# A change to a kernel

A Trainium2 kernel in raw Bass. Each change is traced through the code before it is run; then its result is given, and at the end why.

## The inputs

From the reference program:

~~~python
kernel_name = 'mk_prb_d1_jaxref_r8_9b9305'
~~~

The reference program's inputs, by name, type and shape:

~~~text
L0_attn_X: float32 [2, 1024, 256]
L0_attn_W_in: float32 [768, 256]
L0_attn_b_in: float32 [768]
L0_attn_W_out: float32 [256, 256]
L0_attn_b_out: float32 [256]
L0_ffn_gate_w: float32 [64, 256]
L0_ffn_gate_up_proj: float32 [64, 256, 192]
L0_ffn_down_proj: float32 [64, 96, 256]
L0_ffn_shared_gate_w: float32 [192, 256]
L0_ffn_shared_up_w: float32 [192, 256]
L0_ffn_shared_down_w: float32 [256, 192]
~~~

## The kernel

This version passes the check below. Parts that the changes do not touch are left out, as marked.

~~~python
from contextlib import ExitStack
import concourse.bass as bass
from concourse import mybir
F32 = mybir.dt.float32
F32R = mybir.dt.float32r
U32 = mybir.dt.uint32
I32 = mybir.dt.int32
ALU = mybir.AluOpType
ACT = mybir.ActivationFunctionType
AX_X = mybir.AxisListType.X
P = 128
D = 256
KD = D // P
T = 2048
NT = T // P
NG = 4
TG = NT // NG
GT = TG * P
SEQ_TILES = NT // 2
ROT = D // 2
E = 64
TOPK = 6
CAP = 64
I = 96
SI = 2 * I
NP = E // 2
NW = 3
ROW = D + E
SUMROWS = T + CAP
QKV = 3 * D
SH0 = QKV
WCOLS = SH0 + 2 * SI
EPS = 1e-5
LOWEST = -87.3
PADDED = 1.0
CHOSEN = 2.0
EARLY_T = 12
POOL_T = 6
SLOTS_T = 7
WARM_UP = 44
PART = 2
B_CHUNK = (0, 1)
B_CHUNK6 = (0, 1, 4, 5, 6, 7)
B_LOGITS = (2, 3)
B_SLOTS = 3
B_GXT = 0
B_H = 1
B_EO = (2, 3)
B_QK = (4, 5)
B_V = 6
B_A = 7
B_SH = (4, 5, 6)
B_SHD = 7
B_QT = (4, 5)
B_OUT = (6, 7)
FILL = [[] for _ in range(NP)]
for _t in range(EARLY_T, NT):
    FILL[_t - EARLY_T] += [("qkv", _t)]
_at = NT - EARLY_T
FILL[_at + 2] += [("scale", 0)]
FILL[_at + 5] += [("scale", 1)]
for _g in range(NG):
    for _b in range(3):
        FILL[_at + 4 * _g + _b] += [("up", _g, _b)]
    FILL[_at + 4 * _g + 3] += [("hid", _g)]
    FILL[_at + 4 * _g + 4] += [("split", _g)]
    _i = _at + 4 * _g + (6 if _g < NG - 1 else 5)
    FILL[_i] += [("down", 2 * _g)]
    FILL[_i + 1] += [("down", 2 * _g + 1)]
_at += 4 * NG + 2
for _t in range(NT):
    FILL[_t] += [("rotq", _t)]
    FILL[_at + _t * (NP - _at) // NT] += [("qt", _t)]
def build(nc, X, W_in, b_in, W_out, b_out, gate_w, gate_up, down, sh_gate, sh_up, sh_down,
          cos_t, sin_t, out, rows, sums):
    x_d = X.rearrange("b s d -> (b s) d").rearrange("(n p) d -> p n d", p=P)
    out_d = out.rearrange("b s d -> (b s) d").rearrange("(n p) d -> p n d", p=P)
    rows_d = rows.rearrange("(n p) c -> p n c", p=P)
    order = [("norm", 0), ("gate", 0), ("x", 0), ("x", 1), ("norm", 1), ("x", 2), ("x", 3), ("logits", 0)]
    order += [("norm", 2), ("x", 4), ("x", 5), ("logits", 1), ("x", 6), ("x", 7), ("exp", 0), ("logits", 2)]
    order += [("w", 0), ("logits", 3), ("exp", 1), ("w", 1), ("w", 2), ("exp", 2), ("bias", 0), ("w", 3), ("exp", 3)]
    order += [("w", 4), ("key", 0), ("key", 1), ("qkv", 0), ("qkv", 1), ("sd", 0), ("wo", 0)]
    order += [("qkv", t) for t in range(2, SLOTS_T)] + [("slots", 0)] + [("qkv", t) for t in range(SLOTS_T, EARLY_T)]
    chunks = [c for c in order if c[0] in ("gate", "x", "w", "key", "sd", "wo")]
    number = {c: n for n, c in enumerate(chunks)}
    before_qkv = [c for c in order[:order.index(("qkv", 0))] if c in number]
    bank_of = {c: B_CHUNK6[n % 6] if c in before_qkv else B_CHUNK[n % 2] for n, c in enumerate(chunks)}
    freed = {c: max([m + 1 for m, d in enumerate(chunks[:n]) if bank_of[d] == bank_of[c]], default=0)
             for n, c in enumerate(chunks)}
    def lows(n):
        return sum(c[0] in ("gate", "x") for c in chunks[:n])
    with ExitStack() as ctx:
        def sb(name, shape, dt=F32):
            return ctx.enter_context(nc.sbuf_tensor(name, shape, dt))
        def sem(name):
            return ctx.enter_context(nc.semaphore(name))
        x = sb("x", [P, NT, D])
        scores = sb("scores", [P, NT, E])
        xT_hi = sb("xT_hi", [P, KD, T], F32R)
        xT_lo = sb("xT_lo", [P, KD, T], F32R)
        w_raw = sb("w_raw", [P, 12, D])
        sd_raw = sb("sd_raw", [P, KD, SI])
        wT_hi = sb("wT_hi", [P, KD, WCOLS], F32R)
        wT_lo = sb("wT_lo", [P, KD, WCOLS], F32R)
        gateT = sb("gateT", [P, KD, 2 * E], F32R)
        lg = sb("lg", [P, 2, TG, E])
        woT = sb("woT", [P, KD, D])
        woA = sb("woA", [P, 2, KD, D])
        woA_hi = sb("woA_hi", [P, 2, KD, D], F32R)
        woA_lo = sb("woA_lo", [P, 2, KD, D], F32R)
        sdT_hi = sb("sdT_hi", [P, 2, D], F32R)
        sdT_lo = sb("sdT_lo", [P, 2, D], F32R)
        ident = sb("ident", [P, P])
        ones = sb("ones", [P, P], F32R)
        bias_hl = sb("bias_hl", [P, QKV + D], F32R)
        cos = sb("cos", [P, SEQ_TILES, ROT])
        sin = sb("sin", [P, SEQ_TILES, ROT])
        stats = sb("stats", [P, NT, 6])
        mv = sb("mv", [P, NT, 2])
        var = sb("var", [P, NT])
        rstd = sb("rstd", [P, NT])
        nmr = sb("nmr", [P, NT])
        minus_half = sb("minus_half", [P, TG])
        kconst_i = sb("kconst_i", [P, NT], I32)
        kconst = sb("kconst", [P, NT])
        cpart_i = sb("cpart_i", [P, 1], I32)
        cpart = sb("cpart", [P, 1])
        base = sb("base", [P, 1])
        best = sb("best", [P, NT, 8])
        best_sh = sb("best_sh", [P, TG, 8])
        shifted = sb("shifted", [P, 2, TG, E + 2])
        marked = sb("marked", [P, TG, E + 2])
        expo = sb("expo", [P, 2, TG, E])
        esum = sb("esum", [P, NT])
        einv = sb("einv", [P, NT])
        cand = sb("cand", [P, CAP])
        other = sb("other", [E, CAP])
        slots = sb("slots", [E, 2, CAP])
        keyc = sb("keyc", [P, NP])
        tokf = sb("tokf", [P, NP])
        padc = sb("padc", [P, NP])
        from_row = sb("from_row", [P, NP], U32)
        to_row = sb("to_row", [P, NP], U32)
        q = sb("q", [P, NT, D])
        k = sb("k", [P, 3, D])
        v = sb("v", [P, 3, D])
        ksq = sb("ksq", [P, D])
        rot_q = sb("rot_q", [P, 2, ROT])
        rot_k = sb("rot_k", [P, 2, ROT])
        kv = sb("kv", [P, POOL_T, D])
        ss = sb("ss", [P, NT])
        ssm = sb("ssm", [P, NT])
        rnorm = sb("rnorm", [P, NT])
        acol = sb("acol", [P, 4])
        sh_sg = sb("sh_sg", [P, 2, GT])
        sh_hid = sb("sh_hid", [P, 2, GT])
        sh_hi = sb("sh_hi", [P, 2, GT], F32R)
        sh_lo = sb("sh_lo", [P, GT], F32R)
        sh_hi1 = sb("sh_hi1", [P, GT], F32R)
        qT_hi = sb("qT_hi", [P, 2, KD, P], F32R)
        qT_lo = sb("qT_lo", [P, 2, KD, P], F32R)
        gu = sb("gu", [P, NW, 2, KD, 2 * I])
        dn = sb("dn", [I, NW, 2, D])
        gx = sb("gx", [P, 4, ROW])
        gxT = sb("gxT", [P, 2, KD, P])
        sg = sb("sg", [P, I])
        hid = sb("hid", [P, I])
# ... lines 168 to 178 left out
        ps = ctx.enter_context(nc.psum_tensor("ps", [P, 8, 512], F32))
# ... lines 180 to 258 left out
        def tiles(g):
            return range(TG * g, TG * g + TG)
        def logits(t):
            j = t % TG
            return ps[:, B_LOGITS[t // TG % 2], 2 * E * j:2 * E * j + 2 * E]
        def w_cols(n):
            return slice(2 * P * n, min(2 * P * n + 2 * P, WCOLS))
        def rotate(eng, done, a, tmp, c, s):
            pairs = a[:, 0:ROT].rearrange("p (h two) -> p h two", two=2)
            done(eng.tensor_tensor(tmp[:, 0, :], a[:, 0:ROT], c, ALU.mult))
            done(eng.tensor_tensor(tmp[:, 1, :].rearrange("p (h two) -> p h two", two=2), pairs[:, :, ::-1],
                                   s.rearrange("p (h two) -> p h two", two=2), ALU.mult))
            return eng.tensor_tensor(a[:, 0:ROT], tmp[:, 0, :], tmp[:, 1, :], ALU.add)
        def tables(t):
            return cos[:, t % SEQ_TILES, :], sin[:, t % SEQ_TILES, :]
        def rotate_k(eng, done, t):
            eng.wait_ge(qkv_copied, t + 1)
            done(rotate(eng, done, k[:, t % 3, :], rot_k, *tables(t)))
            if t >= POOL_T:
                eng.wait_ge(a_ok, t - POOL_T + 1)
            eng.tensor_tensor(kv[:, t % POOL_T, :], k[:, t % 3, :], v[:, t % 3, :], ALU.mult).then_inc(kv_ok, 1)
        @block.sync
        def _(sp):
# ... lines 282 to 288 left out
            def weights(i):
                if i >= NW:
                    sp.wait_ge(up_ok, i - NW + 1)
                sp.dma_start(gu[:, i % NW, :, :, :],
                             gate_up[2 * i:2 * i + 2].rearrange("e (p k) n -> p e k n", k=KD)).then_inc(gu_in[i % NW], 16)
                if i >= NW:
                    sp.wait_ge(down_ok, i - NW + 1)
                sp.dma_start(dn[:, i % NW, :, :], down[2 * i:2 * i + 2].rearrange("e i d -> i e d")).then_inc(dn_in[i % NW], 16)
            sums_p = sums.rearrange("(p n) d -> p n d", p=P)
            share = 2 * SUMROWS // P // 3
            for g in range(NG):
                sp.wait_ge(xn_ok, TG * g + TG)
                sp.dma_start(rows_d[:, TG * g:TG * g + TG, 0:D], xn[:, TG * g:TG * g + TG, :]).then_inc(xn_out[g], 16)
                if g == 0:
                    sp.dma_start(cos[:, :, :], cos_t.rearrange("(n p) d -> p n d", p=P)).then_inc(table_in, 16)
                    sp.dma_start(sin[:, :, :], sin_t.rearrange("(n p) d -> p n d", p=P)).then_inc(table_in, 16)
                elif g == 1:
                    sp.dma_start(w_raw[:, 8, :], sh_gate[0:P, :]).then_inc(sh_in, 16)
                    sp.dma_start(w_raw[0:SI - P, 9, :], sh_gate[P:SI, :]).then_inc(sh_in, 16)
                    sp.dma_start(w_raw[SI - P:P, 9, :], sh_up[P:SI, :]).then_inc(sh_in, 16)
                    sp.dma_start(w_raw[:, 10, :], sh_up[0:P, :]).then_inc(sh_in, 16)
                elif g == 2:
                    sp.dma_start(sd_raw[:, :, :], sh_down.rearrange("(n p) i -> p n i", p=P)).then_inc(sd_in, 16)
                    sp.dma_start(w_raw[:, 6:8, :], W_out.rearrange("(n p) d -> p n d", p=P)).then_inc(wout_in, 16)
            for n in range(NG):
                sp.wait_ge(scores_ok, n + 1)
                sp.dma_start(rows_d[:, TG * n:TG * n + TG, D:ROW], scores[:, TG * n:TG * n + TG, :]).then_inc(scores_out, 16)
            weights(0)
            weights(1)
            weights(2)
            sp.wait_ge(vconst_ok, 1)
            for n in range(3):
                sp.dma_start(sums_p[:, share * n:share * n + share, :],
                             zeros[:, None, :].to_broadcast([P, share, D])).then_inc(zero_out, 16)
            for i in range(NW, NP):
                weights(i)
            sp.wait_ge(scattered, 16 * NP)
            sp.wait_ge(qt_ok, NT)
            sums_d = sums.rearrange("(s r) d -> s r d", s=2)
            for n in range(NT // PART):
                part = slice(PART * P * n, PART * P * n + PART * P)
                sp.dma_start(q[:, PART * n:PART * n + PART, :],
                             sums_d[0, part, :].rearrange("(n p) d -> p n d", p=P)).then_inc(sum_in[n], 16)
                if n >= 4:
                    sp.wait_ge(total_ok, n - 3)
                sp.dma_start(w_raw[:, PART * (n % 4):PART * (n % 4) + PART, :],
                             sums_d[1, part, :].rearrange("(n p) d -> p n d", p=P)).then_inc(sum_in[n], 16)
            sp.wait_ge(out_done, 16 * NT // PART)
        @block.gpsimd
        def _(pool):
            steps = [0]
            def done(ins):
                steps[0] += 1
                ins.then_inc(gstep, 1)
                pool.wait_ge(gstep, steps[0])
            done(pool.memset(ident[:, :], 0.0))
            pool.affine_select(out=ident[:, :], in_=ident[:, :], compare_op=ALU.not_equal, fill=1.0, base=0,
                               pattern=[[-1, P]], channel_multiplier=1).then_inc(ident_ok, 1)
            pool.wait_ge(ident_ok, 1)
            done(pool.memset(minus_half[:, :], -0.5))
            done(pool.memset(base[0:P // 2, :], float(T)))
            done(pool.memset(base[P // 2:P, :], float(T + SUMROWS)))
            done(pool.iota(kconst_i[:, :], pattern=[[-P, NT]], base=T, channel_multiplier=-1))
            done(pool.iota(cpart_i[0:P // 2, :], pattern=[[0, 1]], base=0, channel_multiplier=1))
            pool.iota(cpart_i[P // 2:P, :], pattern=[[0, 1]], base=0, channel_multiplier=1).then_inc(iota_ok, 1)
            pool.wait_ge(iota_ok, 1)
            def rstds(g):
                pool.wait_ge(var_ok, g + 1)
                s = slice(TG * g, TG * g + TG)
                pool.tensor_tensor(rstd[:, s], var[:, s], minus_half[:, :], ALU.pow).then_inc(rstd_ok, 1)
            def residual(g):
                pool.wait_ge(xn_ok, TG * g + TG)
                s = slice(TG * g, TG * g + TG)
                pool.tensor_tensor(x[:, s, :], x[:, s, :], xn[:, s, :], ALU.add).then_inc(resid_ok, 1)
            def group_scores(g):
                pool.wait_ge(exp_ok, TG * g + TG)
                pool.wait_ge(einv_ok, g + 1)
                s = slice(TG * g, TG * g + TG)
                pool.tensor_tensor(scores[:, s, :], expo[:, g % 2, :, :],
                                   einv[:, s].unsqueeze(2).to_broadcast([P, TG, E]), ALU.mult).then_inc(scores_ok, 1)
            def weight_low(n, c):
                pool.wait_ge(hi_ok, number[c] + 1)
                stage = w_stage[:, n % 2, :]
                if c[0] == "w":
                    cols = w_cols(c[1])
                    m = cols.stop - cols.start
                    pool.tensor_tensor(wT_lo[:, :, cols], stage[:, 0:KD * m].rearrange("p (k m) -> p k m", k=KD),
                                       wT_hi[:, :, cols].bitcast(F32), ALU.subtract).then_inc(wlo_ok, 1)
                else:
                    st = stage.rearrange("p (k m) -> p k m", k=2)
                    done(pool.tensor_tensor(sdT_lo[:, 0, :], st[:, 0, :], sdT_hi[:, 0, :].bitcast(F32), ALU.subtract))
                    pool.tensor_tensor(sdT_lo[0:SI - P, 1, :], st[0:SI - P, 1, :],
                                       sdT_hi[0:SI - P, 1, :].bitcast(F32), ALU.subtract).then_inc(wlo_ok, 1)
            def inverse_norms(t, n):
                pool.wait_ge(qkv_copied, t + n)
                done(pool.tensor_scalar(ssm[:, t:t + n], ss[:, t:t + n], 1e-24, None, ALU.max))
                pool.tensor_tensor(rnorm[:, t:t + n], ssm[:, t:t + n], minus_half[:, 0:1].to_broadcast([P, n]),
                                   ALU.pow).then_inc(rnorm_ok, n)
            n_low = 0
            for g in range(NG):
                rstds(g)
            for c in order:
                if c[0] == "x" and c[1] % 2:
                    residual(c[1] // 2)
                elif c[0] == "exp":
                    group_scores(c[1])
                elif c[0] in ("w", "sd"):
                    weight_low(n_low, c)
                    n_low += 1
                elif c[0] == "bias":
                    pool.wait_ge(wlo_ok, n_low)
                    pool.wait_ge(scores_ok, 3)
                    pool.wait_ge(bias_hi_ok, 2)
                    pool.tensor_tensor(bias_hl[32:33, :], bias[32:33, :], bias_top[32:33, :],
                                       ALU.subtract).then_inc(bias_ok, 1)
                    pool.wait_ge(bias_ok, 1)
                elif c[0] == "qkv":
                    if c[1] == 0:
                        pool.wait_ge(table_in, 32)
                    if c[1] < POOL_T:
                        rotate_k(pool, done, c[1])
                        if c[1] == POOL_T - 1:
                            inverse_norms(0, POOL_T)
            def gather(i):
                if i >= 4:
                    pool.wait_ge(gtr_ok, i - 3)
                    pool.wait_ge(wsl_ok, 2 * (i - 3))
                pool.indirect_dma_start(gx[:, i % 4, :], None, rows[:, :],
                                        bass.IndirectOffsetOnAxis(ap=from_row[:, i:i + 1], axis=0),
                                        bounds_check=T - 1, oob_is_err=False).then_inc(gx_in[i % 4], 16)
            pool.wait_ge(index_ok, 1)
            for g in range(NG):
                pool.wait_ge(xn_out[g], 16)
            pool.wait_ge(scores_out, 16 * NG)
            for i in range(4):
                gather(i)
            for t in range(POOL_T, EARLY_T, 2):
                inverse_norms(t, 2)
            gather(4)
            gather(5)
            pool.wait_ge(zero_out, 48)
            for i in range(NP):
                if i + 6 < NP:
                    gather(i + 6)
                for f in FILL[i - 1] if i else []:
                    if f[0] == "qkv":
                        inverse_norms(f[1], 1)
                pool.wait_ge(eo_ok, i + 1)
                if i:
                    pool.wait_ge(scattered, 16 * i)
                pool.indirect_dma_start(sums[:, :], bass.IndirectOffsetOnAxis(ap=to_row[:, i:i + 1], axis=0),
                                        eo[:, i % 4, :], None, bounds_check=2 * SUMROWS - 1, oob_is_err=True,
                                        compute_op=ALU.add).then_inc(scattered, 16)
            pool.wait_ge(scattered, 16 * NP)
        @block.scalar
        def _(act):
            def qkv_copy(t):
                act.wait_ge(qkv_ok, t + 1)
                bank = ps[:, B_QK[t % 2], :]
                act.wait_ge(xn_out[t // TG], 16)
                act.wait_ge(resid_ok, t // TG + 1)
                act.activation(q[:, t, :], bank[:, 0:D], ACT.Copy)
                if t >= 3:
                    act.wait_ge(kv_ok, t - 2)
                act.activation(k[:, t % 3, :], bank[:, D:2 * D], ACT.Copy)
                act.activation(v[:, t % 3, :], ps[:, B_V, 0:D], ACT.Copy).then_inc(v_copied, 1)
                if t:
                    act.wait_ge(qkv_copied, t)
                act.activation(ksq[:, :], bank[:, D:2 * D], ACT.Square,
                               accum_out=ss[:, t:t + 1]).then_inc(qkv_copied, 1)
            n_low = 0
            for c in order:
                if c[0] in ("gate", "x", "w", "key", "sd", "wo"):
                    n = number[c]
                    bank = ps[:, bank_of[c], :]
                    act.wait_ge(chunk_ok, n + 1)
                if c[0] == "norm":
                    act.wait_ge(nmr_ok, c[1] + 1)
                    for t in tiles(c[1]):
                        act.activation(xn[:, t, :], x[:, t, :], ACT.Identity, bias=nmr[:, t:t + 1],
                                       scale=rstd[:, t:t + 1]).then_inc(xn_ok, 1)
                elif c[0] == "gate":
                    act.activation(gateT[:, :, 0:E], bank[:, 0:KD * E].rearrange("p (k e) -> p k e", k=KD),
                                   ACT.Copy).then_inc(hi_ok, 1)
                elif c[0] == "x":
                    g, kd = c[1] // 2, c[1] % 2
                    act.activation(xT_hi[:, kd, GT * g:GT * g + GT], bank, ACT.Copy).then_inc(hi_ok, 1)
                elif c[0] == "w":
                    cols = w_cols(c[1])
                    m = cols.stop - cols.start
                    if n_low >= 2:
                        act.wait_ge(wlo_ok, n_low - 1)
                    act.activation(w_stage[:, n_low % 2, 0:KD * m], bank[:, 0:KD * m], ACT.Copy)
                    act.activation(wT_hi[:, :, cols], bank[:, 0:KD * m].rearrange("p (k m) -> p k m", k=KD),
                                   ACT.Copy).then_inc(hi_ok, 1)
                    n_low += 1
                elif c[0] == "bias":
                    act.wait_ge(bias_in, 64)
                    act.wait_ge(vconst_ok, 2)
                    act.activation(bias_hl[0:1, :], bias[0:1, :], ACT.Copy).then_inc(bias_hi_ok, 1)
                    act.activation(bias_top[32:33, :].bitcast(F32R), bias[32:33, :], ACT.Copy).then_inc(bias_hi_ok, 1)
                elif c[0] == "sd":
                    act.wait_ge(wlo_ok, n_low - 1)
                    b2 = bank.rearrange("p (k m) -> p k m", k=2)
                    st = w_stage[:, n_low % 2, :].rearrange("p (k m) -> p k m", k=2)
                    act.activation(st[:, 0, :], b2[:, 0, :], ACT.Copy)
                    act.activation(st[0:SI - P, 1, :], b2[0:SI - P, 1, :], ACT.Copy)
                    act.activation(sdT_hi[:, 0, :], b2[:, 0, :], ACT.Copy)
                    act.activation(sdT_hi[SI - P:P, 1, :], b2[0:SI - P, 1, :], ACT.Copy)
                    act.activation(sdT_hi[0:SI - P, 1, :], b2[0:SI - P, 1, :], ACT.Copy).then_inc(hi_ok, 1)
                    act.wait_ge(bias_ok, 1)
                    act.wait_ge(vconst_ok, 3)
                    for row in (0, 32):
                        act.activation(sdT_lo[SI - P + row:SI - P + row + 1, 1, :], bias_hl[row:row + 1, QKV:QKV + D],
                                       ACT.Copy).then_inc(sdb_ok, 1)
                    n_low += 1
                elif c[0] == "wo":
                    act.activation(woT[:, :, :], bank.rearrange("p (k m) -> p k m", k=KD), ACT.Copy).then_inc(hi_ok, 1)
                elif c[0] == "key":
                    act.activation(keyT[:, 4 * P * c[1]:4 * P * c[1] + 4 * P], bank, ACT.Copy).then_inc(hi_ok, 1)
                elif c[0] == "exp":
                    g = c[1]
                    if g >= 2:
                        act.wait_ge(scores_ok, g - 1)
                    for j in range(TG):
                        t = TG * g + j
                        act.wait_ge(shifted_ok, t + 1)
                        act.activation(expo[:, g % 2, j, :], shifted[:, g % 2, j, 0:E], ACT.Exp,
                                       accum_out=esum[:, t:t + 1]).then_inc(exp_ok, 1)
                elif c[0] == "qkv":
                    qkv_copy(c[1])
            def gxT_copy(i):
                act.wait_ge(gtr_ok, i + 1)
                if i >= 2:
                    act.wait_ge(up_ok, i - 1)
                act.activation(gxT[:, i % 2, :, :], ps[:, B_GXT, 0:D].rearrange("p (k c) -> p k c", k=KD),
                               ACT.Copy).then_inc(gxT_ok, 1)
            def silu(i):
                act.wait_ge(up_ok, i + 1)
                if i:
                    act.wait_ge(hid_ok, i)
                act.activation(sg[:, :], ps[:, B_H, 0:I], ACT.Silu).then_inc(sg_ok, 1)
            gxT_copy(0)
            silu(0)
            gxT_copy(1)
            for i in range(NP):
                act.wait_ge(ht_ok, i + 1)
                if i + 2 < NP:
                    gxT_copy(i + 2)
                if i:
                    act.wait_ge(down_ok, i)
                act.activation(hidT[:, :], ps[0:I, B_GXT, D:D + P], ACT.Copy).then_inc(hidT_ok, 1)
                if i + 1 < NP:
                    silu(i + 1)
                for f in FILL[i]:
                    if f[0] == "qkv":
                        qkv_copy(f[1])
                    elif f[0] == "hid":
                        g = f[1]
                        act.wait_ge(shup_ok, 3 * g + 3)
                        if g:
                            act.wait_ge(shid_ok, 2 * g)
                        act.activation(sh_sg[:, 0, :], ps[:, B_SH[0], :], ACT.Silu).then_inc(silu_ok, 1)
                        act.activation(sh_sg[0:SI - P, 1, :], ps[0:SI - P, B_SH[1], :], ACT.Silu).then_inc(silu_ok, 1)
                    elif f[0] == "split":
                        g = f[1]
                        act.wait_ge(shid_ok, 2 * g + 1)
                        if g:
# ... lines 557 to 572 left out
        def passes(hi_a, lo_a, hi_b, lo_b):
            return ((hi_a, hi_b), (hi_a, lo_b), (lo_a, hi_b))
# ... lines 575 to 664 left out
            def gx_transposes(i):
                pe.wait_ge(gx_in[i % 4], 16 * (i // 4 + 1))
                if i:
                    pe.wait_ge(gxT_ok, i)
                if i >= 3:
                    pe.wait_ge(hidT_ok, i - 2)
                for kd in range(KD):
                    tr = pe.transpose(ps[:, B_GXT, 0:D][:, P * kd:P * kd + P], gx[:, i % 4, kd:D:KD], ident[:, :])
                tr.then_inc(gtr_ok, 1)
            def shared_up(g, b):
                if b == 0 and g == 0:
                    pe.wait_ge(qkv_copied, NT)
                elif b == 0:
                    pe.wait_ge(shid_ok, 2 * g)
                cols = slice(SH0 + P * b, SH0 + P * b + P)
                mms = [(w[:, kd, cols], xx[:, kd, GT * g:GT * g + GT])
                       for kd in range(KD) for w, xx in passes(wT_hi, wT_lo, xT_hi, xT_lo)]
                for m, (a, r) in enumerate(mms):
                    mm = pe.matmul(ps[:, B_SH[b], :], a, r, start=(m == 0), stop=(m == len(mms) - 1))
                mm.then_inc(shup_ok, 1)
# ... lines 685 to 703 left out
            def q_transposes(t):
                pe.wait_ge(qrot_ok, t + 1)
                pe.wait_ge(shid_ok, 2 * NG)
                if t >= 2:
                    pe.wait_ge(qhi_ok, t - 1)
                    pe.wait_ge(qlo_ok, t - 1)
                for kd in range(KD):
                    tr = pe.transpose(ps[:, B_QT[t % 2], 0:D][:, P * kd:P * kd + P], q[:, t, P * kd:P * kd + P], ident[:, :])
                tr.then_inc(qt_ok, 1)
# ... lines 713 to 727 left out
            def up(i):
                pe.wait_ge(gxT_ok, i + 1)
                pe.wait_ge(gu_in[i % NW], 16 * (i // NW + 1))
                if i:
                    pe.wait_ge(hid_ok, i)
                for kd in range(KD):
                    for e in range(2):
                        mm = pe.matmul(ps[CAP * e:CAP * e + CAP, B_H, 0:2 * I], gxT[:, i % 2, kd, CAP * e:CAP * e + CAP],
                                       gu[:, i % NW, e, kd, :], start=(kd == 0), stop=(kd == KD - 1))
                mm.then_inc(up_ok, 1)
# ... lines 738 to 775 left out
        def _(dve):
            steps = [0]
            def step(ins):
                steps[0] += 1
                ins.then_inc(vstep, 1)
                return steps[0]
            def done(ins):
                dve.wait_ge(vstep, step(ins))
            def layer_stats(g):
                dve.wait_ge(x_in[g], 16)
                for t in tiles(g):
                    n = step(dve.bn_stats(stats[:, t, :], x[:, t, :]))
                dve.wait_ge(vstep, n)
                for t in tiles(g):
                    n = step(dve.bn_aggr(mv[:, t, :], stats[:, t, :]))
                dve.wait_ge(vstep, n)
                dve.tensor_scalar(var[:, TG * g:TG * g + TG], mv[:, TG * g:TG * g + TG, 1], EPS, None,
                                  ALU.add).then_inc(var_ok, 1)
            def minus_mean(g):
                s = slice(TG * g, TG * g + TG)
                dve.wait_ge(rstd_ok, g + 1)
                dve.scalar_tensor_tensor(out=nmr[:, s], in0=mv[:, s, 0], scalar=-1.0, in1=rstd[:, s],
                                         op0=ALU.mult, op1=ALU.mult).then_inc(nmr_ok, 1)
            def normalise(g):
                dve.wait_ge(rstd_ok, g + 1)
                dve.wait_ge(xn_ok, TG * g)
                for t in tiles(g):
                    dve.tensor_scalar(xn[:, t, :], x[:, t, :], mv[:, t, 0:1], rstd[:, t:t + 1],
                                      ALU.subtract, ALU.mult).then_inc(xn_ok, 1)
            def low_part(c):
                n = number[c]
                bank = ps[:, bank_of[c], :]
                dve.wait_ge(hi_ok, n + 1)
                if c[0] == "gate":
                    dve.tensor_tensor(gateT[:, :, E:2 * E], bank[:, 0:KD * E].rearrange("p (k e) -> p k e", k=KD),
                                      gateT[:, :, 0:E].bitcast(F32), ALU.subtract).then_inc(lo_ok, 1)
                else:
                    g, kd = c[1] // 2, c[1] % 2
                    s = slice(GT * g, GT * g + GT)
                    dve.tensor_tensor(xT_lo[:, kd, s], bank, xT_hi[:, kd, s].bitcast(F32), ALU.subtract).then_inc(lo_ok, 1)
            def choose(g):
                dve.wait_ge(logits_ok, g + 1)
                if g >= 2:
                    dve.wait_ge(shifted_ok, TG * (g - 1))
                halves = ps[:, B_LOGITS[g % 2], :].rearrange("p (t h e) -> p t h e", h=2, e=E)
                done(dve.tensor_copy(lg[:, g % 2, :, :], halves[:, :, 0, :]))
                dve.tensor_tensor(lg[:, g % 2, :, :], lg[:, g % 2, :, :], halves[:, :, 1, :], ALU.add).then_inc(lg_ok, 1)
                dve.wait_ge(lg_ok, g + 1)
                for j, t in enumerate(tiles(g)):
                    n = step(dve.max(best[:, t, :], lg[:, g % 2, j, :]))
                dve.wait_ge(vstep, n)
                if g >= 2:
                    dve.wait_ge(exp_ok, TG * (g - 1))
                for j, t in enumerate(tiles(g)):
                    dve.tensor_scalar(shifted[:, g % 2, j, 0:E], lg[:, g % 2, j, :], best[:, t, 0:1], LOWEST,
                                      ALU.subtract, ALU.max).then_inc(shifted_ok, 1)
                s = slice(TG * g, TG * g + TG)
                done(dve.tensor_tensor(best_sh[:, :, 0:TOPK], best[:, s, 0:TOPK],
                                       best[:, s, 0:1].to_broadcast([P, TG, TOPK]), ALU.subtract))
                done(dve.tensor_scalar(best_sh[:, :, 0:TOPK], best_sh[:, :, 0:TOPK], LOWEST, None, ALU.max))
                dve.wait_ge(shifted_ok, TG * g + TG)
                for j in range(TG):
                    n = step(dve.match_replace(marked[:, j, :], best_sh[:, j, :], shifted[:, g % 2, j, :], CHOSEN))
                dve.wait_ge(vstep, n)
                j0 = TG * g % SEQ_TILES
                dve.scalar_tensor_tensor(out=key[:, j0:j0 + TG, g // 2, :], in0=marked[:, :, 0:E], scalar=CHOSEN,
                                         in1=kconst[:, s].unsqueeze(2).to_broadcast([P, TG, E]),
                                         op0=ALU.is_equal, op1=ALU.mult).then_inc(marked_ok, 1)
            def invert_sums(g):
                s = slice(TG * g, TG * g + TG)
                dve.wait_ge(exp_ok, TG * g + TG)
                dve.reciprocal(einv[:, s], esum[:, s]).then_inc(einv_ok, 1)
            dve.memset(zeros[:, :], 0.0).then_inc(vconst_ok, 1)
            n = step(dve.memset(shifted[:, :, :, E:E + 2], PADDED))
            n = step(dve.memset(best_sh[:, :, TOPK:8], PADDED))
            dve.memset(bias_hl[:, :].bitcast(F32), 0.0).then_inc(vconst_ok, 1)
            n = step(dve.memset(ones[:, :].bitcast(F32), 1.0))
            dve.memset(sdT_lo[SI - P:P, 1, :].bitcast(F32), 0.0).then_inc(vconst_ok, 1)
            dve.memset(sh_hi1[SI - P:P, :].bitcast(F32), 1.0).then_inc(vconst_ok, 1)
            dve.wait_ge(iota_ok, 1)
            n = step(dve.tensor_copy(kconst[:, :], kconst_i[:, :]))
            n = step(dve.tensor_copy(cpart[:, :], cpart_i[:, :]))
            dve.wait_ge(vstep, n)
            layer_stats(0)
            layer_stats(1)
            minus_mean(0)
            layer_stats(2)
            minus_mean(1)
            low_part(("gate", 0))
            low_part(("x", 0))
            low_part(("x", 1))
            layer_stats(3)
            minus_mean(2)
            low_part(("x", 2))
            low_part(("x", 3))
            normalise(3)
            choose(0)
            low_part(("x", 4))
            low_part(("x", 5))
            choose(1)
            low_part(("x", 6))
            low_part(("x", 7))
            invert_sums(0)
            choose(2)
            invert_sums(1)
            choose(3)
            invert_sums(2)
            invert_sums(3)
            dve.wait_ge(hi_ok, number[("key", 1)] + 1)
            for r in range(CAP // 8):
                done(dve.max(cand[:, 8 * r:8 * r + 8], keyT[:, :]))
                if r + 1 < CAP // 8:
                    done(dve.match_replace(keyT[:, :], cand[:, 8 * r:8 * r + 8], keyT[:, :], -1.0))
            done(dve.tensor_copy(other[:, :], cand[E:2 * E, ::-1]))
            for copy in range(2):
                n = step(dve.tensor_tensor(slots[:, copy, :], cand[0:E, :], other[:, :], ALU.max))
            dve.wait_ge(vstep, n)
            dve.sem_inc(slots_ok, 1)
            dve.wait_ge(slotsT_ok, 1)
            slotsT = ps[:, B_SLOTS, 0:E].rearrange("c (i two) -> c i two", two=2)
            n = step(dve.tensor_copy(keyc[0:CAP, :], slotsT[0:CAP, :, 0]))
            done(dve.tensor_copy(keyc[CAP:P, :], slotsT[CAP:P, :, 1]))
            n = step(dve.tensor_scalar(tokf[:, :], keyc[:, :], -1.0, float(T), ALU.mult, ALU.add))
            done(dve.tensor_scalar(padc[:, :], keyc[:, :], 0.0, cpart[:, :], ALU.is_equal, ALU.mult))
            n = step(dve.tensor_scalar(from_row[:, :], tokf[:, :], float(T - 1), None, ALU.min))
            done(dve.scalar_tensor_tensor(out=to_row[:, :], in0=padc[:, :], scalar=base[:, :], in1=keyc[:, :],
                                          op0=ALU.add, op1=ALU.subtract))
            dve.sem_inc(index_ok, 1)
            def scale_wout(s):
                if s == 0:
                    dve.wait_ge(aT_ok, 1)
                    dve.wait_ge(hi_ok, number[("wo", 0)] + 1)
                    dve.tensor_copy(acol[:, :], ps[:, B_A, 0:4]).then_inc(acol_ok, 1)
                    dve.wait_ge(acol_ok, 1)
                for kd in range(KD):
                    a = acol[:, 2 * s + kd:2 * s + kd + 1]
                    n = step(dve.tensor_scalar(woA[:, s, kd, :], woT[:, kd, :], a, None, ALU.mult))
                dve.wait_ge(vstep, n)
                done(dve.tensor_copy(woA_hi[:, s, :, :], woA[:, s, :, :]))
                dve.tensor_tensor(woA_lo[:, s, :, :], woA[:, s, :, :], woA_hi[:, s, :, :].bitcast(F32),
                                  ALU.subtract).then_inc(woa_ok, 1)
            dve.wait_ge(table_in, 32)
            dve.wait_ge(kv_ok, POOL_T)
            def accumulate(t):
                s = t // SEQ_TILES
                dve.wait_ge(kv_ok, t + 1)
                dve.wait_ge(rnorm_ok, t + 1)
                if t:
                    dve.wait_ge(a_ok, t)
                if t % SEQ_TILES == 0:
                    dve.tensor_scalar(acc[:, s, :], kv[:, t % POOL_T, :], rnorm[:, t:t + 1], None, ALU.mult).then_inc(a_ok, 1)
                else:
                    dve.scalar_tensor_tensor(out=acc[:, s, :], in0=kv[:, t % POOL_T, :], scalar=rnorm[:, t:t + 1],
                                             in1=acc[:, s, :], op0=ALU.mult, op1=ALU.add).then_inc(a_ok, 1)
            for t in range(POOL_T):
                accumulate(t)
            for t in range(POOL_T, EARLY_T):
                rotate_k(dve, done, t)
                if t - POOL_T >= 2:
                    accumulate(t - 2)
            accumulate(EARLY_T - 2)
            accumulate(EARLY_T - 1)
            def take_scores(i):
                dve.wait_ge(gx_in[i % 4], 16 * (i // 4 + 1))
                if i >= 4:
                    dve.wait_ge(hid_ok, i - 3)
                for e in range(2):
                    s = slice(CAP * e, CAP * e + CAP)
                    dve.tensor_copy(wsl[s, i % 4:i % 4 + 1], gx[s, i % 4, D + 2 * i + e:D + 2 * i + e + 1]).then_inc(wsl_ok, 1)
            def hidden(i):
                dve.wait_ge(sg_ok, i + 1)
                dve.wait_ge(wsl_ok, 2 * i + 2)
                if i:
                    dve.wait_ge(ht_ok, i)
                dve.scalar_tensor_tensor(out=hid[:, :], in0=sg[:, :], scalar=wsl[:, i % 4:i % 4 + 1],
                                         in1=ps[:, B_H, I:2 * I], op0=ALU.mult, op1=ALU.mult).then_inc(hid_ok, 1)
            def output(i):
                dve.wait_ge(down_ok, i + 1)
                if i >= 4:
                    dve.wait_ge(scattered, 16 * (i - 3))
                dve.tensor_copy(eo[:, i % 4, :], ps[:, B_EO[i % 2], 0:D]).then_inc(eo_ok, 1)
            def add_dense(t):
                dve.wait_ge(dense_ok, t + 1)
                dve.wait_ge(shadd_ok, NT // 2)
                dve.tensor_tensor(x[:, t, :], ps[:, B_OUT[t % 2], 0:D], x[:, t, :], ALU.add).then_inc(dadd_ok, 1)
            take_scores(0)
            take_scores(1)
            hidden(0)
            for i in range(NP):
                if i:
                    output(i - 1)
                for f in FILL[i - 2] if i >= 2 else []:
                    if f[0] == "qkv":
                        accumulate(f[1])
                for f in FILL[i - 1] if i else []:
                    if f[0] == "qkv":
                        rotate_k(dve, done, f[1])
                    elif f[0] == "scale":
                        scale_wout(f[1])
                    elif f[0] == "down":
                        t2 = f[1]
                        xx = x[:, 2 * t2:2 * t2 + 2, :]
                        dve.wait_ge(shd_ok, t2 + 1)
                        dve.wait_ge(resid_ok, NG)
                        dve.tensor_tensor(xx, ps[:, B_SHD, :].rearrange("p (n d) -> p n d", n=2), xx,
                                          ALU.add).then_inc(shadd_ok, 1)
                if i + 2 < NP:
                    take_scores(i + 2)
                if i + 1 < NP:
                    hidden(i + 1)
                for f in FILL[i]:
                    if f[0] == "rotq":
                        t = f[1]
                        dve.wait_ge(qkv_copied, t + 1)
                        if t:
                            dve.wait_ge(qrot_ok, t)
                        rotate(dve, done, q[:, t, :], rot_q, *tables(t)).then_inc(qrot_ok, 1)
                    elif f[0] == "hid":
                        g = f[1]
                        dve.wait_ge(silu_ok, 2 * g + 1)
                        if g:
                            dve.wait_ge(shhi_ok, 2 * g)
                            dve.wait_ge(shlo_ok, 2 * g)
                        dve.tensor_tensor(sh_hid[:, 0, :], sh_sg[:, 0, :], ps[:, B_SH[2], :], ALU.mult).then_inc(shid_ok, 1)
                        dve.wait_ge(silu_ok, 2 * g + 2)
                        dve.tensor_tensor(sh_hid[0:SI - P, 1, :], sh_sg[0:SI - P, 1, :], ps[SI - P:P, B_SH[1], :],
                                          ALU.mult).then_inc(shid_ok, 1)
                    elif f[0] == "split":
                        g = f[1]
                        dve.wait_ge(shhi_ok, 2 * g + 1)
                        if g:
                            dve.wait_ge(shd_ok, 2 * g)
                        dve.tensor_tensor(sh_lo[:, :], sh_hid[:, 0, :], sh_hi[:, 0, :].bitcast(F32),
                                          ALU.subtract).then_inc(shlo_ok, 1)
                        dve.wait_ge(shhi_ok, 2 * g + 2)
                        dve.tensor_tensor(sh_hi[SI - P:P, 1, :], sh_hid[0:SI - P, 1, :],
                                          sh_hi[0:SI - P, 1, :].bitcast(F32), ALU.subtract).then_inc(shlo_ok, 1)
                    elif f[0] == "qt":
                        t = f[1]
                        dve.wait_ge(qhi_ok, t + 1)
                        if t >= 2:
                            dve.wait_ge(dense_ok, t - 1)
                        dve.tensor_tensor(qT_lo[:, t % 2, :, :], ps[:, B_QT[t % 2], 0:D].rearrange("p (k c) -> p k c", k=KD),
                                          qT_hi[:, t % 2, :, :].bitcast(F32), ALU.subtract).then_inc(qlo_ok, 1)
                        if t >= 2:
                            add_dense(t - 2)
            add_dense(NT - 2)
            output(NP - 1)
            add_dense(NT - 1)
            dve.wait_ge(dadd_ok, NT)
            for n in range(NT // PART):
                s = slice(PART * n, PART * n + PART)
                dve.wait_ge(sum_in[n], 32)
                dve.tensor_tensor(x[:, s, :], x[:, s, :], q[:, s, :], ALU.add).then_inc(half_sum, 1)
                dve.wait_ge(half_sum, n + 1)
                dve.tensor_tensor(x[:, s, :], x[:, s, :], w_raw[:, PART * (n % 4):PART * (n % 4) + PART, :],
                                  ALU.add).then_inc(total_ok, 1)
_INS = ['L0_attn_X', 'L0_attn_W_in', 'L0_attn_b_in', 'L0_attn_W_out', 'L0_attn_b_out', 'L0_ffn_gate_w',
        'L0_ffn_gate_up_proj', 'L0_ffn_down_proj', 'L0_ffn_shared_gate_w', 'L0_ffn_shared_up_w',
        'L0_ffn_shared_down_w']
_OUTS = [((2, 1024, 256), 'float32')]
def rope_tables(seq, rot):
    import numpy as _np
    inv = (1.0 / _np.float32(10000.0) ** (_np.arange(0, rot, 2, dtype=_np.float32) / _np.float32(rot))).astype(_np.float32)
    angle = _np.repeat(_np.arange(seq, dtype=_np.float32)[:, None] * inv[None, :], 2, axis=-1)
    sign = _np.where(_np.arange(rot) % 2 == 0, _np.float32(-1), _np.float32(1))
    return _np.cos(angle).astype(_np.float32), (_np.sin(angle) * sign).astype(_np.float32)
def kernel(**inputs):
    import numpy as _np
    import concourse.bacc as _bacc
    from concourse import mybir as _mybir
    from concourse.bass_utils import run_bass_kernel_spmd as _run
    nc = _bacc.Bacc("TRN2", target_bir_lowering=False, num_devices=1)
    arrays, args = {}, []
    named = [(name, _np.ascontiguousarray(inputs[name])) for name in _INS]
    named += list(zip(("cos_table", "sin_table"), rope_tables(1024, 128)))
    for name, a in named:
        arrays[f"in_{name}_dram"] = a
        args.append(nc.dram_tensor(f"in_{name}_dram", a.shape, _mybir.dt.from_np(a.dtype), kind="ExternalInput").ap())
    for i, (shape, dtype) in enumerate(_OUTS):
        dt = _mybir.dt.from_np(_np.dtype(dtype))
        args.append(nc.dram_tensor(f"out_{i}_dram", shape, dt, kind="ExternalOutput").ap())
    rows = nc.dram_tensor("token_rows", (T, ROW), _mybir.dt.float32, kind="Internal").ap()
    sums = nc.dram_tensor("expert_sums", (2 * SUMROWS, D), _mybir.dt.float32, kind="Internal").ap()
    build(nc, *args, rows, sums)
    r = _run(nc, [arrays], core_ids=[0])
    return r.results[0]["out_0_dram"]
~~~

## The check

Each version is built for the chip and then run in the instruction-level simulator with its race detector on. The run must end, and the outputs must be finite and agree with the reference within bounds. A version can fail by a data race, a semaphore race, a deadlock, NaN or inf, wrong values, a read of memory that it has not written, or a refusal by the build. The simulator fills memory that was never written with NaN and refuses most reads of bytes that still belong to an earlier tile.

## Change 1, to the kernel above

~~~diff
--- before.py
+++ after.py
@@ -34,7 +34,7 @@
 LOWEST = -87.3
 PADDED = 1.0
 CHOSEN = 2.0
-EARLY_T = 12
+EARLY_T = 10
 POOL_T = 6
 SLOTS_T = 7
 WARM_UP = 44
@@ -423,7 +423,7 @@
             for i in range(4):
                 gather(i)
             for t in range(POOL_T, EARLY_T, 2):
-                inverse_norms(t, 2)
+                inverse_norms(t, min(2, EARLY_T - t))
             gather(4)
             gather(5)
             pool.wait_ge(zero_out, 48)
@@ -929,12 +929,10 @@
                                              in1=acc[:, s, :], op0=ALU.mult, op1=ALU.add).then_inc(a_ok, 1)
             for t in range(POOL_T):
                 accumulate(t)
-            for t in range(POOL_T, EARLY_T):
+            for t in range(POOL_T, EARLY_T - 1):
                 rotate_k(dve, done, t)
                 if t - POOL_T >= 2:
                     accumulate(t - 2)
-            accumulate(EARLY_T - 2)
-            accumulate(EARLY_T - 1)
             def take_scores(i):
                 dve.wait_ge(gx_in[i % 4], 16 * (i // 4 + 1))
                 if i >= 4:
@@ -960,7 +958,10 @@
                 dve.tensor_tensor(x[:, t, :], ps[:, B_OUT[t % 2], 0:D], x[:, t, :], ALU.add).then_inc(dadd_ok, 1)
             take_scores(0)
             take_scores(1)
+            rotate_k(dve, done, EARLY_T - 1)
             hidden(0)
+            for t in range(EARLY_T - 3, EARLY_T):
+                accumulate(t)
             for i in range(NP):
                 if i:
                     output(i - 1)
~~~

### Trace

1. The diff, in order.
 - `EARLY_T` goes from 12 to 10. This alters `order`, `FILL` indices through `_at`, and the tile range of qkv work.
 - Pool: the count becomes `min(2, EARLY_T - t)`, touching `ssm`, `rnorm` and `rnorm_ok`.
 - DVE: the early rotate loop stops at `EARLY_T - 1`, and two trailing accumulates are removed.
 - DVE: `rotate_k(9)` moves between `take_scores(1)` and `hidden(0)`, and `accumulate(7..9)` follow. They touch `k`, `rot_k`, `kv`, `acc`, `kv_ok` and `a_ok`.

2. FILL by hand. qkv 10..15 go to `FILL[0..5]`, so `_at`=6. The scales sit at 8 and 11, and the first up is at 6. hid 3 is at 21, split 3 at 22, down 6 and 7 at 23 and 24. Then `_at`=24 and qt t sits at 24 + t*8//16: 0,1 at 24 and 14,15 at 31. Every index is below 32, and no tile is missing or doubled.

3. Tile coverage on DVE. Accumulates 0..5 come first; `range(6, 9)` rotates 6, 7, 8 and accumulates 6. Next come rotate 9 and accumulates 7, 8, 9. In the main loop, rotate 10 is at i=1 and accumulate 10 at i=2; rotate 15 is at i=6 and accumulate 15 at i=7. `a_ok` waits of t are met in order.

4. Pool counts. `range(6, 10, 2)` gives t=6 and t=8, both with n=2, so `min` changes nothing. `rnorm_ok` is 6+2+2=10, then one per tile to 16. `accumulate(9)` needs 10.

5. Can the early part deadlock? `accumulate(6)` needs `rnorm_ok` 7, hence `qkv_copied` 8. `qkv_copy(7)` needs `kv_ok` 5, which Pool supplies. Pool also needs `index_ok`, which DVE raised earlier. Gathers 0..3 have no slot waits, so `take_scores(0)` and `(1)` are served. `rotate_k(9)` needs `qkv_copied` 10; ACT copies tile 9 before `gxT_copy(0)` and needs `kv_ok` 7, from rotate 6. Its `a_ok` wait is 4, already met. No cycle.

6. Does `accumulate(8)` or `(9)` wait on something behind `gather(4)`? Pool runs `inverse_norms(8, 2)` before `gather(4)`, whose `wsl_ok` 2 is already given. `gather(6)` needs `wsl_ok` 6 from `take_scores(2)` at DVE i=0, after `accumulate(9)`, whose `rnorm_ok` 10 came earlier. Closed.

7. ACT in the loop: `qkv_copy(i + 10)` needs rotate i+7. At i=0 and 1 these are rotates 7 and 8. At i=2 it is rotate 9, issued before `hidden(0)`. At i=5 it is rotate 12, at DVE i=3. DVE rotate 10 at i=1 needs ACT's copy at i=0, whose `kv_ok` wait needs only rotate 7.

8. Last qkv trip: accumulate 15 at DVE i=7 needs Pool i=6, past `gather(12)`. That wants `wsl_ok` 18, from `take_scores(8)` at DVE i=6, and `gtr_ok` 9. `output(6)` wants `scattered` 48, from Pool i=2. No circular wait appears in printed lines.

9. Hazards on moved reads. `kv[:, 3]` is written by rotate 9 after `a_ok` 4. The `rot_k` uses are separated by `done`. `k[:, 0]` is rewritten by copy 12 only after `kv_ok` 10. Each accumulate waits for `kv_ok` t+1 and the preceding `a_ok`, covering the same-engine read-after-write that the Trainium skill's VectorE page says the DRAIN does not protect. `hidden(0)` waits `wsl_ok` 2.

10. PSUM. sd used bank 0 and wo bank 1, and ACT reads both before copying tile 2. `gx_in[0]` follows `index_ok`, then slots, after qkv 6. Exact waits inside project are left out, but bank reuse of `B_QK` requires earlier copies, and the smaller `EARLY_T` drops only tiles 10 and 11 from before the experts. `shared_up(0, 0)` waits `qkv_copied` 16, so bank 4..6 reuse is ordered.

11. Tail. qt 0,1 share an iteration with down 7, as with 12. DVE i=25 handles down 7 before `add_dense(0)`, so `shadd_ok` 8 is met. qt 14 and 15 now both sit in `FILL[31]`, where 15 used to be alone. DVE adds 12 and 13 there, then 14 and 15 after. Where PE issues dense is left out; two qt per iteration already occurred at the first two positions, but not at the last one.

12. Weighing: no fault follows from the printed lines. The riskiest new access is `rotate_k(9)` ahead of `hidden(0)`; ACT's program order, with copy 9 before `gxT_copy(0)`, closes it. The doubled qt at i=31 remains a small unseen risk. The forecast is a pass.

Verdict before the run: it passes the check (chance of passing: 87 in 100).

### Result

The version passed the check.

## Why change 1 passed

A near version deadlocked:

~~~text
DeadlockException: Deadlock detected!
simulate(): machine quiescent with 18 timeline(s) still parked — deadlock:
  Core 0: DVE waits for an instruction of its own.
  Core 0: DVE is stuck at I-3776 (TensorTensor, kernel.py:958): shadd_ok (Sem160) is 7 and must be >= 8. DVE I-3782 (TensorTensor, kernel.py:981) would add 1, but comes 4 instructions after this wait, on the same engine.
  Core 0: PE is stuck at I-2574 (Matmult, kernel.py:724): shadd_ok (Sem160) is 7 and must be >= 8. DVE I-3782 (TensorTensor, kernel.py:981) would add 1, but comes 4 instructions after I-3776, where DVE is stuck.
[cut]
~~~

From that version to this one:

~~~diff
--- before.py
+++ after.py
@@ -35,5 +35,5 @@
 PADDED = 1.0
 CHOSEN = 2.0
-EARLY_T = 9
+EARLY_T = 10
 POOL_T = 6
 SLOTS_T = 7
~~~

The fragile place is the tail of the `FILL` schedule, which `EARLY_T` shifts. DVE issues the add for `("down", 7)` from `FILL[i - 1]`, but `qt` from `FILL[i]`. In program order, `add_dense(0)`, called at `qt` 2, must follow the last shared add, because it does `dve.wait_ge(shadd_ok, NT // 2)`, that is 8.

With 10, `_at` starts at 6, down 7 lies in `FILL[24]`, and `FILL[_at + _t * (NP - _at) // NT]` gives 24 + t*8//16: `qt` 0 and 1 at 24, `qt` 2 at 25. DVE at i=25 performs the down 7 add first and then `add_dense(0)`, so the wait finds 8.

With 9, `_at` starts at 7, so down 7 moves one later, to `FILL[25]`, while 25 + t*7//16 puts `qt` 0, 1 and 2 all in 25. DVE at i=25 reaches `add_dense(0)` with down 7 due only at i=26. The message says exactly this: I-3776 needs `shadd_ok` 8 and has 7, and I-3782, which adds the missing 1, follows it on DVE. PE is stuck on the same count.

The deciding rule comes from the code and the message: an engine cannot wait for an increment placed later in its own stream. Only `EARLY_T` differs between the two versions.

The trace in hindsight. The forecast was right. Step 11 decided it: "DVE i=25 handles down 7 before `add_dense(0)`", resting on step 2's placement of down 7 and of `qt` 0,1 in `FILL[24]`. The recounts of `FILL`, semaphore values and slots hold; Step 12 ranks `rotate_k(9)` as the riskiest access, while the near failure shows the tightest margin was the one step 11 closed: a third `qt` in down 7's entry hangs. Step 10 rests partly on left-out waits in project, and step 11 leaves dense's place on PE open. The run settles the doubled `qt` in `FILL[31]` and those waits for the simulator; a chip run is not run.

To carry over. When a constant shifts a computed schedule, recompute for each value where the last producing step and the first consuming step land on the same engine, including items read one trip late (`FILL[i - 1]`) against items read at once (`FILL[i]`) and how integer division bunches them.
